# Attention loop of the decoder layer: score units split into two halves in the shared plan, and the value products moved one step later between the halves

A Trainium2 kernel in raw Bass, reviewed for correctness before it was run.

## The reference

~~~python
import numpy as np
import jax
import jax.numpy as jnp
def _softmax(x, axis=-1):
    return jax.nn.softmax(x, axis=axis)
def _gelu(x):
    return jax.nn.gelu(x, approximate=True)
def _silu(x):
    return jax.nn.silu(x)
def _sigmoid(x):
    return jax.nn.sigmoid(x)
def _layernorm(x, axis=-1, eps=1e-05):
    m = jnp.mean(x, axis=axis, keepdims=True)
    v = jnp.var(x, axis=axis, keepdims=True)
    return (x - m) / jnp.sqrt(v + eps)
def _scatter_add(tgt, idx, src, axis=0):
    return tgt.at[idx].add(src)
def _segment_sum(src, seg, n):
    return jax.ops.segment_sum(src, seg, n)
kernel_name = 'mk_decoder_preln_d1_seqx_r4_db1b48'
def setup_inputs(seed: int=0):
    np.random.seed(seed)
    _w = jnp.asarray
    def _rec_inputs():
        import jax
        import jax.numpy as jnp
        _rk = jax.random.key(seed)
        x = 6.313e-05 + 0.9998 * jax.random.normal(jax.random.fold_in(_rk, 1), (4, 1024, 256), jnp.float32)
        _lenS = 1024 - jax.random.randint(jax.random.fold_in(_rk, 7), (4,), 0, max(1, 1024 // 4) + 1, jnp.int32)
        _lenS2 = 77 - jax.random.randint(jax.random.fold_in(_rk, 8), (4,), 0, max(1, 77 // 4) + 1, jnp.int32)
        _ctx_1024P = jax.random.normal(jax.random.fold_in(_rk, 11), (4, 16, 256), jnp.float32)
        _ctx_1024c = jax.random.dirichlet(jax.random.fold_in(_rk, 511), 0.3 * jnp.ones((16,), jnp.float32), (4, 77))
        _ctx_1024t = jnp.einsum('bsk,bkd->bsd', _ctx_1024c, _ctx_1024P)
        _ctx_1024t = _ctx_1024t * jax.lax.rsqrt(jnp.mean(jnp.square(_ctx_1024t)) + 1e-12) * 0.953939
        ctx_1024 = -0.000214406 + 1.00034 * (_ctx_1024t + 0.3 * jax.random.normal(jax.random.fold_in(_rk, 611), (4, 77, 256), jnp.float32))
        return (x, ctx_1024)
    x, ctx_1024 = _rec_inputs()
    def _L0_attn_setup():
        import jax, jax.numpy as jnp
        import numpy as np
        EPS = 1e-05
        NUM_HEADS = 16
        FEATURE_DIM = 16
        CHUNK = 64
        def _phi(x):
            f = x.shape[-1]
            return (x[..., :, None] * x[..., None, :]).reshape(*x.shape[:-1], f * f)
        key = jax.random.key(seed)
        ks = jax.random.split(key, 5)
        b, l, d = (4, 512, 256)
        h, f = (NUM_HEADS, FEATURE_DIM)
        hd = d // h
        scale = 0.02
        return {'hidden_states': jax.random.normal(ks[0], (b, l, d), jnp.float32), 'Wq': jax.random.normal(ks[1], (d, h * f), jnp.float32) * scale, 'Wk': jax.random.normal(ks[2], (d, h * f), jnp.float32) * scale, 'Wv': jax.random.normal(ks[3], (d, h * hd), jnp.float32) * scale, 'Wo': jax.random.normal(ks[4], (h * hd, d), jnp.float32) * scale}
    _L0_attn_all = _L0_attn_setup()
    _L0_attn_in = {k: v for k, v in _L0_attn_all.items() if k in ('Wq', 'Wk', 'Wv', 'Wo')}
    del _L0_attn_all
    def _L0_xattn_setup():
        import jax, jax.numpy as jnp
        import numpy as np
        from jax import lax
        BIG = jnp.float32(1e+30)
        def _pairwise_euclidean(a, b):
            aa = jnp.sum(a * a, axis=-1)[:, None]
            bb = jnp.sum(b * b, axis=-1)[None, :]
            ab = a @ b.T
            return jnp.sqrt(jnp.maximum(aa + bb - 2.0 * ab, 0.0))
        def _dtw_cost(D):
            row0 = jnp.cumsum(D[0])
            def row_step(prev_row, d_row):
                first = d_row[0] + prev_row[0]
                def col_step(left, inp):
                    d_ij, up, diag = inp
                    r = d_ij + jnp.minimum(jnp.minimum(up, left), diag)
                    return (r, r)
                _, rest = lax.scan(col_step, first, (d_row[1:], prev_row[1:], prev_row[:-1]))
                row = jnp.concatenate([first[None], rest])
                return (row, row)
            _, rows = lax.scan(row_step, row0, D[1:])
            return jnp.concatenate([row0[None], rows], axis=0)
        def _backtrack(R, T1, T2):
            L = T1 + T2 - 1
            def step(carry, _):
                i, j, done = carry
                valid = jnp.logical_not(done)
                cd = jnp.where((i > 0) & (j > 0), R[jnp.maximum(i - 1, 0), jnp.maximum(j - 1, 0)], BIG)
                cu = jnp.where(i > 0, R[jnp.maximum(i - 1, 0), j], BIG)
                cl = jnp.where(j > 0, R[i, jnp.maximum(j - 1, 0)], BIG)
                choice = jnp.argmin(jnp.stack([cd, cu, cl]))
                ni = jnp.where(choice <= 1, i - 1, i)
                nj = jnp.where((choice == 0) | (choice == 2), j - 1, j)
                at_origin = (i == 0) & (j == 0)
                ni = jnp.where(at_origin, 0, ni)
                nj = jnp.where(at_origin, 0, nj)
                return ((ni, nj, done | at_origin), (i, j, valid))
            init = (jnp.int32(T1 - 1), jnp.int32(T2 - 1), jnp.bool_(False))
            _, (i_idx, j_idx, valid) = lax.scan(step, init, None, length=L)
            return (i_idx, j_idx, valid)
        def _align_one(small, large):
            T_small, d = small.shape
            T_large = large.shape[0]
            D = _pairwise_euclidean(small, large)
            R = _dtw_cost(D)
            i_idx, j_idx, valid = _backtrack(R, T_small, T_large)
            contrib = small[i_idx] * valid[:, None].astype(small.dtype)
            expanded = jnp.zeros((T_large, d), dtype=small.dtype).at[j_idx].add(contrib)
            return expanded
        key = jax.random.key(seed)
        k1, k2 = jax.random.split(key)
        teacher = jax.random.normal(k1, (16, 100, 256), dtype=jnp.float32)
        student = jax.random.normal(k2, (16, 150, 256), dtype=jnp.float32)
        return {'teacher_features': teacher, 'student_features': student}
    _L0_xattn_all = _L0_xattn_setup()
    _L0_xattn_in = {k: v for k, v in _L0_xattn_all.items() if k in ()}
    del _L0_xattn_all
    def _L0_ffn_setup():
        import jax, jax.numpy as jnp
        import numpy as np
        D_MODEL = 256
        EXPANSION = 4
        D_HIDDEN = D_MODEL * EXPANSION
        NUM_STAGES = int(np.log2(D_HIDDEN))
        def butterfly(y, weights, dim):
            lead = y.shape[:-1]
            for stage in range(weights.shape[0]):
                s = 2 ** stage
                nb = dim // (2 * s)
                yr = y.reshape(*lead, nb, 2, s)
                a = yr[..., 0, :]
                b = yr[..., 1, :]
                w = weights[stage].reshape(nb, s, 2, 2)
                na = w[..., 0, 0] * a + w[..., 0, 1] * b
                nb2 = w[..., 1, 0] * a + w[..., 1, 1] * b
                y = jnp.stack([na, nb2], axis=-2).reshape(*lead, dim)
            return y
        key = jax.random.key(seed)
        ks = jax.random.split(key, 6)
        B, S = (4, 512)
        x = jax.random.normal(ks[0], (B, S, D_MODEL), jnp.float32)
        W_exp = jax.random.normal(ks[1], (D_MODEL, D_HIDDEN), jnp.float32) * 0.02
        b_exp = jnp.zeros((D_HIDDEN,), jnp.float32)
        up_weights = jax.random.normal(ks[2], (NUM_STAGES, D_HIDDEN // 2, 2, 2), jnp.float32) * 0.02
        up_bias = jnp.zeros((D_HIDDEN,), jnp.float32)
        down_weights = jax.random.normal(ks[3], (NUM_STAGES, D_HIDDEN // 2, 2, 2), jnp.float32) * 0.02
        W_con = jax.random.normal(ks[4], (D_HIDDEN, D_MODEL), jnp.float32) * 0.02
        b_con = jnp.zeros((D_MODEL,), jnp.float32)
        down_bias = jnp.zeros((D_MODEL,), jnp.float32)
        return dict(x=x, W_exp=W_exp, b_exp=b_exp, up_weights=up_weights, up_bias=up_bias, down_weights=down_weights, W_con=W_con, b_con=b_con, down_bias=down_bias)
    _L0_ffn_all = _L0_ffn_setup()
    _L0_ffn_in = {k: v for k, v in _L0_ffn_all.items() if k in ('W_exp', 'b_exp', 'up_weights', 'up_bias', 'down_weights', 'W_con', 'b_con', 'down_bias')}
    del _L0_ffn_all
    return {'x': x, 'ctx_1024': ctx_1024, 'L0_attn_Wq': _L0_attn_in['Wq'], 'L0_attn_Wk': _L0_attn_in['Wk'], 'L0_attn_Wv': _L0_attn_in['Wv'], 'L0_attn_Wo': _L0_attn_in['Wo'], 'L0_ffn_W_exp': _L0_ffn_in['W_exp'], 'L0_ffn_b_exp': _L0_ffn_in['b_exp'], 'L0_ffn_up_weights': _L0_ffn_in['up_weights'], 'L0_ffn_up_bias': _L0_ffn_in['up_bias'], 'L0_ffn_down_weights': _L0_ffn_in['down_weights'], 'L0_ffn_W_con': _L0_ffn_in['W_con'], 'L0_ffn_b_con': _L0_ffn_in['b_con'], 'L0_ffn_down_bias': _L0_ffn_in['down_bias']}
def reference(x, ctx_1024, L0_attn_Wq, L0_attn_Wk, L0_attn_Wv, L0_attn_Wo, L0_ffn_W_exp, L0_ffn_b_exp, L0_ffn_up_weights, L0_ffn_up_bias, L0_ffn_down_weights, L0_ffn_W_con, L0_ffn_b_con, L0_ffn_down_bias):
    import jax
    import jax.numpy as jnp
    def _L0_attn_ref(hidden_states, Wq, Wk, Wv, Wo):
        import jax, jax.numpy as jnp
        import numpy as np
        EPS = 1e-05
        NUM_HEADS = 16
        FEATURE_DIM = 16
        CHUNK = 64
        def _phi(x):
            f = x.shape[-1]
            return (x[..., :, None] * x[..., None, :]).reshape(*x.shape[:-1], f * f)
        b, l, d = hidden_states.shape
        h, f = (NUM_HEADS, FEATURE_DIM)
        hd = d // h
        q = (hidden_states @ Wq).reshape(b, l, h, f).transpose(0, 2, 1, 3)
        k = (hidden_states @ Wk).reshape(b, l, h, f).transpose(0, 2, 1, 3)
        v = (hidden_states @ Wv).reshape(b, l, h, hd).transpose(0, 2, 1, 3)
        q = q * f ** (-0.5)
        n = l // CHUNK
        qc = q.reshape(b, h, n, CHUNK, f)
        kc = k.reshape(b, h, n, CHUNK, f)
        vc = v.reshape(b, h, n, CHUNK, hd)
        phi_q = _phi(qc)
        phi_k = _phi(kc)
        mask = jnp.tril(jnp.ones((CHUNK, CHUNK), dtype=q.dtype))
        def step(carry, inp):
            S, z = carry
            pq, pk, qi, ki, vi = inp
            inter_o = jnp.einsum('bhcf,bhfd->bhcd', pq, S)
            inter_z = jnp.einsum('bhcf,bhf->bhc', pq, z)
            A = jnp.einsum('bhcf,bhsf->bhcs', qi, ki) ** 2 * mask
            intra_o = jnp.einsum('bhcs,bhsd->bhcd', A, vi)
            intra_z = A.sum(-1)
            o = (inter_o + intra_o) / (inter_z + intra_z + EPS)[..., None]
            S = S + jnp.einsum('bhcf,bhcd->bhfd', pk, vi)
            z = z + pk.sum(2)
            return ((S, z), o)
        f2 = f * f
        S0 = jnp.zeros((b, h, f2, hd), q.dtype)
        z0 = jnp.zeros((b, h, f2), q.dtype)
        xs = (jnp.moveaxis(phi_q, 2, 0), jnp.moveaxis(phi_k, 2, 0), jnp.moveaxis(qc, 2, 0), jnp.moveaxis(kc, 2, 0), jnp.moveaxis(vc, 2, 0))
        _, o = jax.lax.scan(step, (S0, z0), xs)
        o = jnp.moveaxis(o, 0, 2).reshape(b, h, l, hd)
        o = o.transpose(0, 2, 1, 3).reshape(b, l, h * hd)
        return o @ Wo
    def _L0_xattn_ref(teacher_features, student_features):
        import jax, jax.numpy as jnp
        import numpy as np
        from jax import lax
        BIG = jnp.float32(1e+30)
        def _pairwise_euclidean(a, b):
            aa = jnp.sum(a * a, axis=-1)[:, None]
            bb = jnp.sum(b * b, axis=-1)[None, :]
            ab = a @ b.T
            return jnp.sqrt(jnp.maximum(aa + bb - 2.0 * ab, 0.0))
        def _dtw_cost(D):
            row0 = jnp.cumsum(D[0])
            def row_step(prev_row, d_row):
                first = d_row[0] + prev_row[0]
                def col_step(left, inp):
                    d_ij, up, diag = inp
                    r = d_ij + jnp.minimum(jnp.minimum(up, left), diag)
                    return (r, r)
                _, rest = lax.scan(col_step, first, (d_row[1:], prev_row[1:], prev_row[:-1]))
                row = jnp.concatenate([first[None], rest])
                return (row, row)
            _, rows = lax.scan(row_step, row0, D[1:])
            return jnp.concatenate([row0[None], rows], axis=0)
        def _backtrack(R, T1, T2):
            L = T1 + T2 - 1
            def step(carry, _):
                i, j, done = carry
                valid = jnp.logical_not(done)
                cd = jnp.where((i > 0) & (j > 0), R[jnp.maximum(i - 1, 0), jnp.maximum(j - 1, 0)], BIG)
                cu = jnp.where(i > 0, R[jnp.maximum(i - 1, 0), j], BIG)
                cl = jnp.where(j > 0, R[i, jnp.maximum(j - 1, 0)], BIG)
                choice = jnp.argmin(jnp.stack([cd, cu, cl]))
                ni = jnp.where(choice <= 1, i - 1, i)
                nj = jnp.where((choice == 0) | (choice == 2), j - 1, j)
                at_origin = (i == 0) & (j == 0)
                ni = jnp.where(at_origin, 0, ni)
                nj = jnp.where(at_origin, 0, nj)
                return ((ni, nj, done | at_origin), (i, j, valid))
            init = (jnp.int32(T1 - 1), jnp.int32(T2 - 1), jnp.bool_(False))
            _, (i_idx, j_idx, valid) = lax.scan(step, init, None, length=L)
            return (i_idx, j_idx, valid)
        def _align_one(small, large):
            T_small, d = small.shape
            T_large = large.shape[0]
            D = _pairwise_euclidean(small, large)
            R = _dtw_cost(D)
            i_idx, j_idx, valid = _backtrack(R, T_small, T_large)
            contrib = small[i_idx] * valid[:, None].astype(small.dtype)
            expanded = jnp.zeros((T_large, d), dtype=small.dtype).at[j_idx].add(contrib)
            return expanded
        return jax.vmap(_align_one)(teacher_features, student_features)
    def _L0_ffn_ref(x, W_exp, b_exp, up_weights, up_bias, down_weights, W_con, b_con, down_bias):
        import jax, jax.numpy as jnp
        import numpy as np
        D_MODEL = 256
        EXPANSION = 4
        D_HIDDEN = D_MODEL * EXPANSION
        NUM_STAGES = int(np.log2(D_HIDDEN))
        def butterfly(y, weights, dim):
            lead = y.shape[:-1]
            for stage in range(weights.shape[0]):
                s = 2 ** stage
                nb = dim // (2 * s)
                yr = y.reshape(*lead, nb, 2, s)
                a = yr[..., 0, :]
                b = yr[..., 1, :]
                w = weights[stage].reshape(nb, s, 2, 2)
                na = w[..., 0, 0] * a + w[..., 0, 1] * b
                nb2 = w[..., 1, 0] * a + w[..., 1, 1] * b
                y = jnp.stack([na, nb2], axis=-2).reshape(*lead, dim)
            return y
        h = jnp.einsum('bsd,dh->bsh', x, W_exp) + b_exp
        h = butterfly(h, up_weights, D_HIDDEN)
        h = jax.nn.gelu(h + up_bias, approximate=False)
        h = butterfly(h, down_weights, D_HIDDEN)
        y = jnp.einsum('bsh,hd->bsd', h, W_con) + b_con
        return y + down_bias
    x = x + _L0_attn_ref(_layernorm(x, axis=-1), L0_attn_Wq, L0_attn_Wk, L0_attn_Wv, L0_attn_Wo)
    x = x + _L0_xattn_ref(ctx_1024, _layernorm(x, axis=-1))
    x = x + _L0_ffn_ref(_layernorm(x, axis=-1), L0_ffn_W_exp, L0_ffn_b_exp, L0_ffn_up_weights, L0_ffn_up_bias, L0_ffn_down_weights, L0_ffn_W_con, L0_ffn_b_con, L0_ffn_down_bias)
    return x
_drawn_inputs = setup_inputs
def setup_inputs(seed=0):
    import zlib
    import numpy as np
    out = dict(_drawn_inputs(seed))
    spreads = {'L0_ffn_b_exp': (0.0, 0.1),
     'L0_ffn_up_bias': (0.0, 0.1),
     'L0_ffn_b_con': (0.0, 0.1),
     'L0_ffn_down_bias': (0.0, 0.1)}
    factors = {'L0_attn_Wq': 7.132, 'L0_attn_Wk': 6.892, 'L0_attn_Wv': 5.319, 'L0_attn_Wo': 5.216}
    for name, (base, spread) in spreads.items():
        noise = np.random.default_rng([zlib.crc32(name.encode()), seed]).standard_normal(out[name].shape)
        drawn = base * np.exp(spread * noise) if base else spread * noise
        out[name] = jnp.asarray(drawn.astype(out[name].dtype))
    for name, factor in factors.items():
        out[name] = (out[name] * factor).astype(out[name].dtype)
    return out
~~~

## The kernel before

This version passed the check below.

Parts that the change does not touch are left out, as marked.

~~~python
from contextlib import ExitStack
import concourse.bass as bass
from concourse import mybir
F32 = mybir.dt.float32
BF16 = mybir.dt.bfloat16
ALU = mybir.AluOpType
ACT = mybir.ActivationFunctionType
AX = mybir.AxisListType
P = 128
B, L, D = 4, 1024, 256
NH, HD = 16, 16
S = 77
HID = 1024
KD = D // P
TT = L // P
HALF = 512
HT = HID // P
NG = 4
GH = NH // NG
PARTS = 3
Q_PART = [0, 0, 0, 1, 1, 2]
K_PART = [0, 1, 2, 0, 1, 0]
STACK = len(Q_PART) * HD
LN_EPS, Z_EPS = 1e-5, 1e-5
W_BLK = 16
CB = L // W_BLK
T = S + W_BLK - 1
BIG = 1e30
N_STAGE = 10
DC = D + 1
CH, GRP, RING = 23, 4, 8
CP = CB + 2
def attention_steps():
    return [(g, qc, kt) for g in range(NG) for qc in range(L // HALF) for kt in range((qc + 1) * HALF // P)]
def norm_units(kind, b):
    return ([("stats", kind, b, i) for i in range(4)] + [("variance", kind, b), ("rstd", kind, b)]
            + [("normal", kind, b, i) for i in range(4)])
def spread(parts, fill):
    plan = []
    for n, units in enumerate(parts):
        plan += units + fill[n * len(fill) // len(parts):(n + 1) * len(fill) // len(parts)]
    return plan
def make_plan():
    ns = len(attention_steps())
    front = lambda b: norm_units("x", b) + [("turn_x", b, i) for i in range(4)] + [("qk", b, i) for i in range(8)]
    back = lambda b: norm_units("student", b) + [("turn_s", b, i) for i in range(4)] + [("dist", b, i) for i in range(2)]
    values = lambda b: [("value", b, i) for i in range(TT // 2)]
    warp = [("warp_start",)] + [("forward", t) for t in range(T)] + [("moves",)] + [("backward", t) for t in reversed(range(T))]
    ready = lambda b: ([("along", b, i) for i in range(TT // 2)] + norm_units("ffn", b)
                       + [("turn_f", b, i) for i in range(4)])
    plan = [("context", b) for b in range(B)] + [("w_exp", i) for i in range(4)]
    plan += front(0) + values(0) + [("scores", 0, 0)]
    for b in range(B):
        steps = [([("scores", b, n + 1)] if n + 1 < ns else []) + [("products", b, n)] for n in range(ns)]
        last = b + 1 == B
        fill = (back(b - 1) if b else []) + ([("w1", i) for i in range(4)] + [("bias",)] if last else front(b + 1))
        plan += steps[0] + spread(steps[1:-3], fill) + sum(steps[-3:], [])
        if not last:
            plan += values(b + 1) + [("scores", b + 1, 0)]
        plan += [("wo", b, i) for i in range(TT // 2)]
    plan += back(B - 1) + warp + ready(0)
    for b in range(B):
        plan += [("hidden", b, 0, m) for m in range(HT)]
        plan += spread([[("hidden", b, 1, m)] for m in range(HT)], ready(b + 1) if b + 1 < B else [])
        plan += [("out", b, i) for i in range(TT // 2)]
    return plan
ITEM_KINDS = ("context", "w_exp", "turn_x", "qk", "value", "wo", "turn_s", "dist", "w1", "along", "turn_f", "out")
def layer(nc, x, ctx_in, Wq, Wk, Wv, Wo, W_exp, b_exp, up_w, up_b, down_w, W_con, b_con, down_b, out):
    steps = attention_steps()
    NS = len(steps)
    diag = [n for n, (g, qc, kt) in enumerate(steps) if kt * P >= qc * HALF]
    last_of = [n for n, (g, qc, kt) in enumerate(steps) if (kt + 1) * P == (qc + 1) * HALF]
    NO = len(last_of)
    def span(n):
        g, qc, kt = steps[n]
        q0 = max(qc * HALF, kt * P)
        return q0, (qc + 1) * HALF - q0
    plan = make_plan()
    item_of = {u: k for k, u in enumerate(u for u in plan if u[0] in ITEM_KINDS)}
    norm_of = {u[1:3]: k for k, u in enumerate(u for u in plan if u[0] == "variance")}
    def made(*unit):
        return item_of[unit] + 1
    def bank(*unit):
        return item_of[unit] % 2
    qk_dram = nc.dram_tensor("qk_parts", (B, 2, PARTS, D, L), BF16, kind="Internal").ap()
    dist_dram = nc.dram_tensor("dist", (B, W_BLK * (T + 1) * CB), F32, kind="Internal").ap()
    path_dram = nc.dram_tensor("path", (B, W_BLK * (T + 1) * CB), BF16, kind="Internal").ap()
    def by_step(dram, b):
        return dram[b, 0:W_BLK * T * CB].rearrange("(w t c) -> w t c", w=W_BLK, t=T)
    def by_row(dram, b):
        return dram[b].rearrange("(w t c) -> t w c", w=W_BLK, t=T + 1)[0:S]
    mix_dram = nc.dram_tensor("mix", (HID, DC), F32, kind="Internal").ap()
    with ExitStack() as ctx:
        def sb(name, shape, dt=F32):
            return ctx.enter_context(nc.sbuf_tensor(name, shape, dt))
        def sem(name):
            return ctx.enter_context(nc.semaphore(name))
        X = sb("X", [P, B, TT, D])
        CTX = sb("CTX", [S, B, D])
        CTXT = sb("CTXT", [P, B, KD, S])
        AA = sb("AA", [S, B])
        IDENT = sb("IDENT", [P, P])
        ONES = sb("ONES", [P, S])
        MASK = sb("MASK", [P, P])
        WQKV = sb("WQKV", [P, KD, 3 * D])
        WOP = sb("WOP", [P, 2, D])
        BIAS = sb("BIAS", [P, D])
        BIAS2 = sb("BIAS2", [P, D])
        UPB = sb("UPB", [P, HT])
        BEFF = sb("BEFF", [P, HT])
        BEXP = sb("BEXP", [P, 8])
        ZT = sb("ZT", [P, HALF // 32])
        MIXA = sb("MIXA", [P, 8, DC])
        MIXT = sb("MIXT", [P, 4, DC])
        W1R = sb("W1R", [P, 8, DC])
        W2E = sb("W2E", [P, HT, DC])
        COEF = sb("COEF", [P, 2 * N_STAGE, 4, 4])
        STATS = sb("STATS", [P, TT, 6])
        MV = sb("MV", [P, TT, 2])
        VE = sb("VE", [P, TT])
        SD = sb("SD", [P, TT])
        RS = sb("RS", [P, TT])
        CORNER = sb("CORNER", [P, 1])
        START = sb("START", [P, 1])
        MOVE = sb("MOVE", [P, CB + 1], BF16)
        ENTER = sb("ENTER", [P, CB], BF16)
        FIRST = sb("FIRST", [P, CB + 1], BF16)
        XX = sb("XX", [P, TT * D + KD * L])
        XN = XX[:, 0:TT * D].rearrange("p (t d) -> p t d", t=TT)
        XNT = XX[:, TT * D:TT * D + KD * L].rearrange("p (k t) -> p k t", k=KD)
        ARENA = sb("ARENA", [P, ARENA_WORDS])
        at = [0]
        def view(words, dt=F32):
            a = ARENA[:, at[0]:at[0] + words]
            at[0] += words
            assert at[0] <= ARENA_WORDS, at[0]
            return a if dt == F32 else a.bitcast(dt)
        def view_back():
            return (view(KD * L).rearrange("p (k t) -> p k t", k=KD), view(KD * L).rearrange("p (k t) -> p k t", k=KD),
                    view(L), view(L))
        QP = view(2 * 2 * PARTS * L // 2, BF16).rearrange("p (m s c t) -> p m s c t", m=2, s=2, c=PARTS)
        at[0] = 0
        BACK = [view_back()] * (B - 1)
        R1 = ARENA[:, at[0]:at[0] + HALF]
        ROWS = view((RING + 1) * (CB + 1)).rearrange("p (t c) -> p t c", t=RING + 1)
        MINS = view(RING * CB).rearrange("p (t c) -> p t c", t=RING)
        UPM = view(GRP * CB // 2, BF16).rearrange("p (t c) -> p t c", t=GRP)
        warp_end = at[0]
        at[0] = 0
        DSK = view(2 * CH * CB).rearrange("p (u t c) -> p u t c", u=2, t=CH)
        CODE = view((T + 1) * CP // 2, BF16).rearrange("p (t c) -> p t c", t=T + 1)
        LEFT = XX[:, 0:T * CP // 2].bitcast(BF16).rearrange("p (t c) -> p t c", t=T)
        at[0] = warp_end
        QST = view(2 * GH * L // 2, BF16).rearrange("p (u j t) -> p u j t", u=2, j=GH)
        KST = view(2 * GH * L // 2, BF16).rearrange("p (u j t) -> p u j t", u=2, j=GH)
        V1 = view(TT * NH * 32).rearrange("p (t h e) -> p t h e", t=TT, h=NH)
        A = view(2 * GH * HALF).rearrange("p (u j q) -> p u j q", u=2, j=GH)
        ONT = view(2 * L).rearrange("p (g t) -> p g t", g=2)
        TR = view(HALF).rearrange("p (t e) -> p t e", e=32)
        TB = view(2 * HALF).rearrange("p (q t e) -> p q t e", q=2, e=32)
        ZERO = TB.rearrange("p q t e -> p (q t e)")[:, 0:W_BLK * (T + 1) * CB // P]
        WE = A
        at[0] = warp_end
        BACK = BACK + [view_back()]
        XN_LAST = view(TT * D).rearrange("p (t d) -> p t d", t=TT)
        at[0] = warp_end
        HGE = view(2 * HT * HALF).rearrange("p (u m t) -> p u m t", u=2, m=HT)
        OUTB = view(2 * 2 * D).rearrange("p (u t d) -> p u t d", u=2, t=2)
        XFT = [XNT, view(KD * L).rearrange("p (k t) -> p k t", k=KD)]
        XB = view(TT * D).rearrange("p (t d) -> p t d", t=TT)
        PT = view(B * L)[0:S].rearrange("p (b t) -> p b t", b=B)
        W1E = MIXA.rearrange("p r d -> p (r d)")[:, 0:KD * HID].rearrange("p (k h) -> p k h", k=KD)
        psS = ctx.enter_context(nc.psum_tensor("psS", [P, 2, 2, HALF], F32))
        psO = ctx.enter_context(nc.psum_tensor("psO", [P, 2, HALF], F32))
        psW = ctx.enter_context(nc.psum_tensor("psW", [P, 2, HALF], F32))
# ... lines 176 to 191 left out
        s_stack = [sem("s_stack_even"), sem("s_stack_odd")]
        s_qk = sem("s_qk")
        s_sq = sem("s_sq")
        s_mask = sem("s_mask")
        s_av = sem("s_av")
        s_o_read = sem("s_o_read")
        s_ont = sem("s_ont")
# ... lines 199 to 220 left out
        LAYOUT = {"A": (P, 1), "C": (16, 8), "D": (2, 64), "B": (1, P)}
        UP = [("A", [0, 1, 2]), ("C", [3, 4, 5]), ("D", [6, 7, 8]), ("B", [9])]
        DOWN = [(name, list(reversed(stages))) for name, stages in reversed(UP)]
        LOWBIT = {"A": 0, "C": 3, "D": 6, "B": 7}
# ... lines 225 to 235 left out
        def _(sp):
# ... lines 237 to 246 left out
            sp.dma_start(BIAS2[:], down_b.rearrange("(a n) -> a n", a=1).to_broadcast([P, D])).then_inc(s_bias_in, 16)
            sp.dma_start(UPB[:], up_b.rearrange("(m p) -> p m", p=P), allow_slow_non_contiguous=True).then_inc(s_bias_in, 16)
            def parts_out(b, m):
                for i in range(2):
# ... lines 251 to 254 left out
            def stack_in(b, g):
                if b * NG + g >= 2:
                    sp.wait_ge(s_qk, (b * NG + g - 1) * 2 * NS // NG)
                for slot in range(len(Q_PART)):
                    rows = slice(slot * HD, (slot + 1) * HD)
                    for i, (dst, part) in enumerate(((QST, Q_PART), (KST, K_PART))):
                        src = qk_dram[b, i, part[slot]].rearrange("(g j d) t -> g d j t", g=NG, j=GH)[g]
                        sp.dma_start(dst[rows, g % 2], src).then_inc(s_stack[g % 2], 16)
            def dist_out(b):
# ... lines 264 to 304 left out
        def _(pool):
# ... lines 306 to 340 left out
            load(BEXP[:], b_exp.rearrange("(p r) -> p r", r=8))
            def butterfly(plan, which, dst, width):
                for k, (name, stages) in enumerate(plan):
                    if k:
                        mixed()
                        for p0, n, v in pieces(plan[k - 1][0], mix_dram[:, 0:width], 8):
                            load(v, dst[p0:p0 + n, :, 0:width])
                        loaded()
# ... lines 349 to 354 left out
                    for st in stages:
# ... lines 356 to 362 left out
                        for o in range(2):
                            own = cf[:, 3 * o].unsqueeze(3).to_broadcast(shape)
                            other = cf[:, (1 + o) if which == 0 else (2 - o)].unsqueeze(3).to_broadcast(shape)
                            mixed()
                            mix(pool.tensor_tensor(out=new[:, o], in0=old[:, o], in1=own, op=ALU.mult))
# ... lines 368 to 378 left out
            pool.wait_ge(s_coef[1], 16 * N_COEF)
            butterfly(DOWN, 1, W2E, D)
            mixed()
            for p0, n, v in pieces("A", mix_dram[:, 0:D], 8):
                load(v, W2E[p0:p0 + n, :, 0:D])
            loaded()
            for p0, n, v in pieces("B", mix_dram[:, 0:D], 8):
                load(W2E[p0:p0 + n, :, 0:D], v)
            loaded()
            assert (n_mix[0], n_dma[0]) == (N_MIX, N_MIX_DMA), (n_mix, n_dma)
            def distances(k, b):
                pool.dma_start(DSK[32 * b:32 * b + W_BLK, k % 2],
                               by_step(dist_dram, b)[:, k * CH:(k + 1) * CH]).then_inc(s_dsk_in[k % 2], 16)
            for b in range(B - 1):
                pool.wait_ge(s_dist_out[b], 16)
            pool.memset(DSK, 0.0).then_inc(s_dsk0, 1)
            pool.wait_ge(s_dsk0, 1)
            for k in range(2):
                for b in range(B - 1):
                    distances(k, b)
            pool.wait_ge(s_dist_out[B - 1], 16)
            for k in range(2):
                distances(k, B - 1)
            for k in range(2, T // CH):
                pool.wait_ge(s_row, (k - 1) * CH + 1)
                for b in range(B):
                    distances(k, b)
            pool.wait_ge(s_path_out, 16 * 2 * B)
            for b in range(B):
                pool.dma_start(PT[:, b].rearrange("p (w c) -> p w c", w=W_BLK), by_row(path_dram, b)).then_inc(s_pt_in[b], 16)
        @block.scalar
        def _(act):
            for u in plan:
                kind = u[0]
                if kind == "variance":
                    act.wait_ge(s_var, norm_of[u[1:]] + 1)
                    nc.scalar.activation(SD[:], VE[:], ACT.Sqrt).then_inc(s_sd, 1)
                elif kind == "qk":
                    _, b, i = u
                    m, s, h = i // 4, (i // 2) % 2, i % 2
                    if i == 0 and b >= 2:
                        act.wait_ge(s_dist_out[b - 2], 16)
                    act.wait_ge(s_ready, made(*u))
                    nc.scalar.activation(QP[:, m, s, 0, h * HALF:(h + 1) * HALF], psW[:, bank(*u)], ACT.Copy,
                                         scale=0.25 if s == 0 else 1.0).then_inc(s_part1, 1)
                elif kind == "scores":
                    _, b, n = u
                    q0, N = span(n)
                    G = b * NS + n
                    for a in range(2):
                        act.wait_ge(s_qk, 2 * G + a + 1)
                        if G >= 2 and a == 0:
                            act.wait_ge(s_av, G - 1)
                        nc.scalar.activation(A[:, G % 2, 2 * a:2 * a + 2, 0:N], psS[:, a, :, 0:N],
                                             ACT.Square).then_inc(s_sq, 1)
                elif kind == "turn_s":
                    _, b, i = u
                    h, k = i // 2, i % 2
                    act.wait_ge(s_free, made(*u))
                    SNT, SQT = BACK[b][0:2]
                    nc.scalar.activation(SQT[:, k, h * HALF:(h + 1) * HALF], SNT[:, k, h * HALF:(h + 1) * HALF],
                                         ACT.Square).then_inc(s_sqt, 1)
                elif kind == "dist":
                    _, b, h = u
                    act.wait_ge(s_free, made(*u))
                    DSQ, DN = BACK[b][2:4]
                    nc.scalar.activation(DN[0:S, h * HALF:(h + 1) * HALF], DSQ[0:S, h * HALF:(h + 1) * HALF],
                                         ACT.Sqrt).then_inc(s_dn, 1)
                elif kind == "hidden":
                    _, b, h, m = u
                    n = h * HT + m
                    if m == 0 and b == 0:
                        act.wait_ge(s_dist_out[B - 1], 16)
                    if m == 0 and b:
                        act.wait_ge(s_ready, made("out", b - 1, 2 * h + 1))
                    act.wait_ge(s_hid, b * 2 * HT + n + 1)
                    nc.scalar.activation(HGE[:, h, m], psS[:, (n % 4) // 2, n % 2], ACT.Gelu,
                                         bias=BEFF[:, m:m + 1]).then_inc(s_gelu, 1)
        @block.vector
        def _(dve):
            n_vec = [0]
            def vec(ins):
                ins.then_inc(s_vec, 1)
                n_vec[0] += 1
            def settled():
                dve.wait_ge(s_vec, n_vec[0])
            nc.vector.memset(V1[:, :, :, HD:32], 1.0).then_inc(s_ones, 1)
            dve.wait_ge(s_ctx_in, 16)
            sqc = ONT.rearrange("p g t -> p (g t)")[0:S, 0:B * D].rearrange("p (b d) -> p b d", b=B)
            vec(nc.vector.tensor_tensor(out=sqc, in0=CTX[:], in1=CTX[:], op=ALU.mult))
            settled()
            vec(nc.vector.tensor_reduce(AA[:], sqc, axis=AX.X, op=ALU.add))
            dve.wait_ge(s_bias_in, 48)
            vec(nc.vector.tensor_tensor(out=BIAS[:], in0=BIAS[:], in1=BIAS2[:], op=ALU.add))
            def mask(b, n):
                dve.wait_ge(s_sq, 2 * (b * NS + n) + 2)
                blk = A[:, (b * NS + n) % 2, :, 0:P]
                nc.vector.tensor_tensor(out=blk, in0=blk, in1=MASK[:].unsqueeze(1).to_broadcast([P, GH, P]),
                                        op=ALU.mult).then_inc(s_mask, 1)
            def heads_out(b, n):
                g, qc, kt = steps[n]
                o = b * NO + last_of.index(n)
                if (b, n) == (0, last_of[0]):
                    dve.wait_ge(s_zero, 16 * B)
                dve.wait_ge(s_av, b * NS + n + 1)
                nc.vector.transpose(TR.rearrange("p t e -> p (t e)"), psO[:, o % 2]).then_inc(s_o_read, 1)
                dve.wait_ge(s_o_read, o + 1)
# ... lines 486 to 501 left out
            def find_moves(g, part):
                r, rows = g * GRP % RING, slice(g * GRP, (g + 1) * GRP)
                if part == 0:
                    if g and r == 0:
                        nc.vector.tensor_copy(ROWS[:, 0], ROWS[:, RING]).then_inc(s_ring, 1)
                        dve.wait_ge(s_ring, g * GRP // RING)
# ... lines 508 to 516 left out
            def forward(t):
                above = ROWS[:, (t - 1) % RING + 1 if t else 0]
                row, least = ROWS[:, t % RING + 1], MINS[:, t % RING]
                if t % CH == 0:
# ... lines 521 to 542 left out
            def backward(t):
                n = T - 1 - t
                below, row = CODE[:, t + 2] if t + 1 < T else FIRST[:], CODE[:, t + 1]
                dve.wait_ge(s_mark, n + 1)
                nc.vector.scalar_tensor_tensor(out=MOVE[:], in0=row[:, 0:CB + 1], scalar=1.0, in1=below[:, 0:CB + 1],
# ... lines 548 to 555 left out
            for u in plan:
                kind = u[0]
                if kind in ITEM_KINDS and kind != "qk":
                    dve.wait_ge(s_ready, made(*u))
                    got = psW[:, bank(*u)]
# ... lines 561 to 566 left out
                elif kind == "stats":
                    _, what, b, i = u
                    if what == "x" and i == 0:
                        dve.wait_ge(s_x_in, 16 * (b + 1))
                    if what == "student" and i == 0:
                        dve.wait_ge(s_free, made("wo", b, TT // 2 - 1))
                    if what == "ffn" and i == 0:
                        dve.wait_ge(s_free, made("along", b, TT // 2 - 1))
                    for t in (2 * i, 2 * i + 1):
# ... lines 576 to 578 left out
                    settled()
                    for t in range(TT):
                        ins = nc.vector.bn_aggr(MV[:, t], STATS[:, t])
                    vec(ins)
                    settled()
                    nc.vector.tensor_scalar(VE[:], MV[:, :, 1], LN_EPS, None, ALU.add).then_inc(s_var, 1)
                elif kind == "rstd":
                    dve.wait_ge(s_sd, norm_of[u[1:]] + 1)
                    vec(nc.vector.reciprocal(RS[:], SD[:]))
                    settled()
                elif kind == "normal":
                    _, what, b, i = u
                    for t in (2 * i, 2 * i + 1):
                        dst = XN_LAST if (what, b) == ("student", B - 1) else XN
                        ins = nc.vector.tensor_scalar(dst[:, t], X[:, b, t], MV[:, t, 0:1], RS[:, t:t + 1],
                                                      ALU.subtract, ALU.mult)
                    ins.then_inc(s_xn, 1)
                elif kind in ("turn_x", "turn_s", "turn_f"):
                    _, b, i = u
                    h, k = i // 2, i % 2
                    if kind == "turn_s" and i == 0 and b + 1 < B:
                        dve.wait_ge(s_parts_out, 64 * (b + 2))
                    dst = {"turn_x": XNT, "turn_s": BACK[b][0], "turn_f": XFT[b % 2]}[kind]
                    nc.vector.tensor_copy(dst[:, k, h * HALF:(h + 1) * HALF], got).then_inc(s_free, 1)
                elif kind == "qk":
                    _, b, i = u
                    m, s, h = i // 4, (i // 2) % 2, i % 2
                    if i == 0 and b >= 2:
                        dve.wait_ge(s_dist_out[b - 2], 16)
                    part = [QP[:, m, s, c, h * HALF:(h + 1) * HALF] for c in range(PARTS)]
                    dve.wait_ge(s_part1, b * 8 + i + 1)
                    if b or i:
                        dve.wait_ge(s_split, b * 8 + i)
                    nc.vector.scalar_tensor_tensor(out=R1, in0=psW[:, bank(*u)], scalar=0.25 if s == 0 else 1.0,
                                                   in1=part[0], op0=ALU.mult, op1=ALU.subtract).then_inc(s_free, 1)
                    dve.wait_ge(s_free, made(*u))
                    vec(nc.vector.tensor_copy(part[1], R1))
                    settled()
                    nc.vector.tensor_tensor(out=part[2], in0=R1, in1=part[1], op=ALU.subtract).then_inc(s_split, 1)
                elif kind == "value":
                    _, b, i = u
                    for j in range(2):
                        ins = nc.vector.tensor_copy(V1[:, 2 * i + j, :, 0:HD],
                                                    got[:, j * D:(j + 1) * D].rearrange("p (h e) -> p h e", h=NH))
                    ins.then_inc(s_free, 1)
                elif kind == "scores":
                    if u[2] in diag:
                        mask(*u[1:])
                elif kind == "products":
                    if u[2] in last_of:
                        heads_out(*u[1:])
                elif kind in ("wo", "along"):
                    _, b, i = u
                    xs = X[:, b, 2 * i:2 * i + 2]
                    nc.vector.tensor_tensor(out=xs, in0=xs, in1=got.rearrange("p (t d) -> p t d", t=2),
                                            op=ALU.add).then_inc(s_free, 1)
                elif kind == "dist":
                    _, b, h = u
                    DSQ = BACK[b][2]
                    nc.vector.tensor_scalar(DSQ[0:S, h * HALF:(h + 1) * HALF], got[0:S], AA[:, b:b + 1], 0.0,
                                            ALU.add, ALU.max).then_inc(s_free, 1)
                elif kind == "w1":
                    h, k = u[1] // 2, u[1] % 2
                    nc.vector.tensor_copy(W1E[:, k, h * HALF:(h + 1) * HALF], got).then_inc(s_free, 1)
                elif kind == "bias":
                    vec(nc.vector.tensor_tensor(out=BEFF[:], in0=UPB[:], in1=W1R[:, :, D], op=ALU.add))
                elif kind == "warp_start":
                    warp_start()
                elif kind == "forward":
                    forward(*u[1:])
                elif kind == "moves":
                    moves()
                elif kind == "backward":
                    backward(*u[1:])
                elif kind == "out":
                    _, b, i = u
                    if i == 0:
                        if b:
                            dve.wait_ge(s_free, made("out", b - 1, TT // 2 - 1))
                        vec(nc.vector.tensor_tensor(out=XB, in0=X[:, b], in1=BIAS[:].unsqueeze(1).to_broadcast([P, TT, D]),
                                                    op=ALU.add))
                        settled()
                    if b or i >= 2:
                        dve.wait_ge(s_out[i % 2], 16 * (b * TT // 4 + i // 2))
                    nc.vector.tensor_tensor(out=OUTB[:, i % 2], in0=XB[:, 2 * i:2 * i + 2],
                                            in1=got.rearrange("p (t d) -> p t d", t=2), op=ALU.add).then_inc(s_free, 1)
        @block.tensor
        def _(pe):
            pe.wait_ge(s_const, N_CONST)
            pe.wait_ge(s_ctx_in, 16)
            pe.wait_ge(s_ones, 1)
            we = WE.rearrange("p u j q -> p (u j q)")[:, 0:KD * HID].rearrange("p (k c r) -> p k r c", k=KD, r=8)
            def scores(b, n):
                g, qc, kt = steps[n]
                q0, N = span(n)
                G = b * NS + n
                if n % (NS // NG) == 0:
                    pe.wait_ge(s_stack[g % 2], 16 * 2 * len(Q_PART) * (2 * b + g // 2 + 1))
                for a in range(2):
                    if G:
                        pe.wait_ge(s_sq, 2 * G + a - 1)
                    for j in range(2):
                        ins = nc.tensor.matmul(psS[:, a, j, 0:N], KST[0:STACK, g % 2, 2 * a + j, kt * P:(kt + 1) * P],
                                               QST[0:STACK, g % 2, 2 * a + j, q0:q0 + N], start=True, stop=True)
                    ins.then_inc(s_qk, 1)
            def products(b, n):
                g, qc, kt = steps[n]
                q0, N = span(n)
                G = b * NS + n
                o = b * NO + 2 * g + qc
                if n == 0:
                    pe.wait_ge(s_free, made("value", b, TT // 2 - 1))
                pe.wait_ge(s_sq, 2 * G + 2)
                if n in diag:
                    pe.wait_ge(s_mask, b * len(diag) + diag.index(n) + 1)
                if kt == 0 and o >= 2:
                    pe.wait_ge(s_o_read, o - 1)
                for j in range(GH):
                    ins = nc.tensor.matmul(psO[32 * j:32 * j + 32, o % 2, q0 - qc * HALF:q0 - qc * HALF + N],
                                           V1[:, kt, GH * g + j], A[:, G % 2, j, 0:N],
                                           start=kt == 0, stop=n in last_of)
                ins.then_inc(s_av, 1)
            for u in plan:
                kind = u[0]
                if kind in ITEM_KINDS:
                    if item_of[u] >= 2:
                        pe.wait_ge(s_free, item_of[u] - 1)
                    W = psW[:, bank(*u)]
                if kind == "context":
                    for k in range(KD):
                        ins = nc.tensor.transpose(W[:, k * S:(k + 1) * S], CTX[:, u[1], k * P:(k + 1) * P], IDENT[0:S, 0:S])
                elif kind == "w_exp":
                    if u[1] == 0:
                        pe.wait_ge(s_we_in, 16)
                    for r in range(2):
                        for k in range(KD):
                            o = r * D + k * P
                            ins = nc.tensor.transpose(W[:, o:o + P], we[:, k, 2 * u[1] + r], IDENT[:])
                elif kind in ("turn_x", "turn_s", "turn_f"):
                    _, b, i = u
                    h, k = i // 2, i % 2
                    what = {"turn_x": "x", "turn_s": "student", "turn_f": "ffn"}[kind]
                    pe.wait_ge(s_xn, 4 * norm_of[what, b] + 2 * h + 2)
                    src = XN_LAST if (what, b) == ("student", B - 1) else XN
                    for t in range(4):
                        ins = nc.tensor.transpose(W[:, t * P:(t + 1) * P], src[:, 4 * h + t, k * P:(k + 1) * P], IDENT[:])
                elif kind == "qk":
                    _, b, i = u
                    m, s, h = i // 4, (i // 2) % 2, i % 2
                    if i == 0:
                        pe.wait_ge(s_free, made("turn_x", b, 3))
                        if b == 0:
                            pe.wait_ge(s_w_in, 16 * (3 + 2 * GH))
                    for k in range(KD):
                        ins = nc.tensor.matmul(W, WQKV[:, k, s * D + m * P:s * D + (m + 1) * P],
                                               XNT[:, k, h * HALF:(h + 1) * HALF], start=k == 0, stop=k == KD - 1)
                elif kind == "value":
                    _, b, i = u
                    for j in range(2):
                        t = 2 * i + j
                        for k in range(KD):
                            ins = nc.tensor.matmul(W[:, j * D:(j + 1) * D], XNT[:, k, t * P:(t + 1) * P],
                                                   WQKV[:, k, 2 * D:3 * D], start=k == 0, stop=k == KD - 1)
                elif kind == "scores":
                    scores(*u[1:])
                elif kind == "products":
                    products(*u[1:])
                elif kind == "wo":
                    _, b, i = u
                    pe.wait_ge(s_ont, 4 * b + 3 + i // 2)
                    for j in range(2):
                        t = 2 * i + j
                        for g in range(2):
                            ins = nc.tensor.matmul(W[:, j * D:(j + 1) * D], ONT[:, g, t * P:(t + 1) * P], WOP[:, g],
                                                   start=g == 0, stop=g == 1)
                elif kind == "dist":
                    _, b, h = u
                    cols = slice(h * HALF, (h + 1) * HALF)
                    pe.wait_ge(s_free, made("turn_s", b, 2 * h + 1))
                    SNT, SQT = BACK[b][0:2]
                    for k in range(KD):
                        nc.tensor.matmul(W[0:S], CTXT[:, b, k], SNT[:, k, cols], start=k == 0, stop=False)
                    pe.wait_ge(s_sqt, b * 4 + 2 * h + 2)
                    for k in range(KD):
                        ins = nc.tensor.matmul(W[0:S], ONES[:], SQT[:, k, cols], start=False, stop=k == KD - 1)
                elif kind == "w1":
                    h, k = u[1] // 2, u[1] % 2
                    if u[1] == 0:
                        pe.wait_ge(s_mix, N_MIX)
                        pe.wait_ge(s_mix_dma, N_MIX_DMA)
                    for r in range(4):
                        ins = nc.tensor.transpose(W[:, r * P:(r + 1) * P], W1R[:, 4 * h + r, k * P:(k + 1) * P], IDENT[:])
                elif kind == "along":
                    _, b, i = u
                    if i == 0:
                        pe.wait_ge(s_pt_in[b], 16)
                    for j in range(2):
                        t = 2 * i + j
                        ins = nc.tensor.matmul(W[:, j * D:(j + 1) * D], PT[:, b, t * P:(t + 1) * P], CTX[:, b],
                                               start=True, stop=True)
                elif kind == "hidden":
                    _, b, h, m = u
                    n = h * HT + m
                    if m == 0:
                        pe.wait_ge(s_free, made("turn_f", b, 2 * h + 1))
                    if b or n >= 4:
                        pe.wait_ge(s_gelu, b * 2 * HT + n - 3)
                    for k in range(KD):
                        ins = nc.tensor.matmul(psS[:, (n % 4) // 2, n % 2], W1E[:, k, m * P:(m + 1) * P],
                                               XFT[b % 2][:, k, h * HALF:(h + 1) * HALF], start=k == 0, stop=k == KD - 1)
                    ins.then_inc(s_hid, 1)
                elif kind == "out":
                    _, b, i = u
                    h = i // 2
                    pe.wait_ge(s_gelu, b * 2 * HT + (h + 1) * HT)
                    for j in range(2):
                        c = (2 * (i % 2) + j) * P
                        for m in range(HT):
                            ins = nc.tensor.matmul(W[:, j * D:(j + 1) * D], HGE[:, h, m, c:c + P], W2E[:, m, 0:D],
                                                   start=m == 0, stop=m == HT - 1)
                if kind in ITEM_KINDS:
                    ins.then_inc(s_ready, 1)
N_CONST = 6 + 2 + 2 * B
ARENA_WORDS = 27430
N_MIX = 1 + 2 * N_STAGE * 6
N_MIX_DMA = 16 * (1 + 2 * ((1 + 8) + (8 + 2) + (2 + 1)) + 1 + 2)
N_COEF = 3 * 1 + 3 * 8 + 3 * 2 + 1
FROM_LEFT = [W_BLK] + list(range(W_BLK - 1)) + list(range(W_BLK, 32))
FROM_RIGHT = list(range(1, 32)) + [31]
_INS = ['x', 'ctx_1024', 'L0_attn_Wq', 'L0_attn_Wk', 'L0_attn_Wv', 'L0_attn_Wo', 'L0_ffn_W_exp', 'L0_ffn_b_exp',
        'L0_ffn_up_weights', 'L0_ffn_up_bias', 'L0_ffn_down_weights', 'L0_ffn_W_con', 'L0_ffn_b_con', 'L0_ffn_down_bias']
def kernel(**inputs):
# ... lines 811 to 815 left out
    for name in _INS:
        a = np.ascontiguousarray(inputs[name])
        arrays[f"in_{name}"] = a
        args.append(nc.dram_tensor(f"in_{name}", a.shape, mybir.dt.from_np(a.dtype), kind="ExternalInput").ap())
    args.append(nc.dram_tensor("out_0", (B, L, D), F32, kind="ExternalOutput").ap())
# ... lines 821 to 824 left out
~~~

## The change

The attention inner loop is software-pipelined more deeply. Each `("scores", b, n)` unit becomes two units, one per pair of heads, and the products of step n-1 are issued between the two score halves of step n+1. TensorE then has matmul work to run while ScalarE squares the other half of the scores, so it waits less on the square. The buffers stay as they are: two slots of `A`, two halves of `psS` and two banks of `psO`.

~~~diff
--- before.py
+++ after.py
@@ -44,20 +44,22 @@
     ns = len(attention_steps())
     front = lambda b: norm_units("x", b) + [("turn_x", b, i) for i in range(4)] + [("qk", b, i) for i in range(8)]
     back = lambda b: norm_units("student", b) + [("turn_s", b, i) for i in range(4)] + [("dist", b, i) for i in range(2)]
     values = lambda b: [("value", b, i) for i in range(TT // 2)]
+    both = lambda b: [("scores", b, 0, a) for a in range(2)]
     warp = [("warp_start",)] + [("forward", t) for t in range(T)] + [("moves",)] + [("backward", t) for t in reversed(range(T))]
     ready = lambda b: ([("along", b, i) for i in range(TT // 2)] + norm_units("ffn", b)
                        + [("turn_f", b, i) for i in range(4)])
     plan = [("context", b) for b in range(B)] + [("w_exp", i) for i in range(4)]
-    plan += front(0) + values(0) + [("scores", 0, 0)]
+    plan += front(0) + values(0) + both(0)
     for b in range(B):
-        steps = [([("scores", b, n + 1)] if n + 1 < ns else []) + [("products", b, n)] for n in range(ns)]
+        steps = [([("scores", b, n + 1, 0)] if n + 1 < ns else []) + ([("products", b, n - 1)] if n else [])
+                 + ([("scores", b, n + 1, 1)] if n + 1 < ns else []) for n in range(ns)] + [[("products", b, ns - 1)]]
         last = b + 1 == B
         fill = (back(b - 1) if b else []) + ([("w1", i) for i in range(4)] + [("bias",)] if last else front(b + 1))
         plan += steps[0] + spread(steps[1:-3], fill) + sum(steps[-3:], [])
         if not last:
-            plan += values(b + 1) + [("scores", b + 1, 0)]
+            plan += values(b + 1) + both(b + 1)
         plan += [("wo", b, i) for i in range(TT // 2)]
     plan += back(B - 1) + warp + ready(0)
     for b in range(B):
         plan += [("hidden", b, 0, m) for m in range(HT)]
@@ -421,17 +423,15 @@
                     act.wait_ge(s_ready, made(*u))
                     nc.scalar.activation(QP[:, m, s, 0, h * HALF:(h + 1) * HALF], psW[:, bank(*u)], ACT.Copy,
                                          scale=0.25 if s == 0 else 1.0).then_inc(s_part1, 1)
                 elif kind == "scores":
-                    _, b, n = u
+                    _, b, n, a = u
                     q0, N = span(n)
                     G = b * NS + n
-                    for a in range(2):
-                        act.wait_ge(s_qk, 2 * G + a + 1)
-                        if G >= 2 and a == 0:
-                            act.wait_ge(s_av, G - 1)
-                        nc.scalar.activation(A[:, G % 2, 2 * a:2 * a + 2, 0:N], psS[:, a, :, 0:N],
-                                             ACT.Square).then_inc(s_sq, 1)
+                    act.wait_ge(s_qk, 2 * G + a + 1)
+                    if G >= 2 and a == 0:
+                        act.wait_ge(s_av, G - 1)
+                    nc.scalar.activation(A[:, G % 2, 2 * a:2 * a + 2, 0:N], psS[:, a, :, 0:N], ACT.Square).then_inc(s_sq, 1)
                 elif kind == "turn_s":
                     _, b, i = u
                     h, k = i // 2, i % 2
                     act.wait_ge(s_free, made(*u))
@@ -621,10 +621,10 @@
                         ins = nc.vector.tensor_copy(V1[:, 2 * i + j, :, 0:HD],
                                                     got[:, j * D:(j + 1) * D].rearrange("p (h e) -> p h e", h=NH))
                     ins.then_inc(s_free, 1)
                 elif kind == "scores":
-                    if u[2] in diag:
-                        mask(*u[1:])
+                    if u[2] in diag and u[3]:
+                        mask(*u[1:3])
                 elif kind == "products":
                     if u[2] in last_of:
                         heads_out(*u[1:])
                 elif kind in ("wo", "along"):
@@ -667,21 +667,20 @@
             pe.wait_ge(s_const, N_CONST)
             pe.wait_ge(s_ctx_in, 16)
             pe.wait_ge(s_ones, 1)
             we = WE.rearrange("p u j q -> p (u j q)")[:, 0:KD * HID].rearrange("p (k c r) -> p k r c", k=KD, r=8)
-            def scores(b, n):
+            def scores(b, n, a):
                 g, qc, kt = steps[n]
                 q0, N = span(n)
                 G = b * NS + n
-                if n % (NS // NG) == 0:
+                if n % (NS // NG) == 0 and a == 0:
                     pe.wait_ge(s_stack[g % 2], 16 * 2 * len(Q_PART) * (2 * b + g // 2 + 1))
-                for a in range(2):
-                    if G:
-                        pe.wait_ge(s_sq, 2 * G + a - 1)
-                    for j in range(2):
-                        ins = nc.tensor.matmul(psS[:, a, j, 0:N], KST[0:STACK, g % 2, 2 * a + j, kt * P:(kt + 1) * P],
-                                               QST[0:STACK, g % 2, 2 * a + j, q0:q0 + N], start=True, stop=True)
-                    ins.then_inc(s_qk, 1)
+                if G:
+                    pe.wait_ge(s_sq, 2 * G + a - 1)
+                for j in range(2):
+                    ins = nc.tensor.matmul(psS[:, a, j, 0:N], KST[0:STACK, g % 2, 2 * a + j, kt * P:(kt + 1) * P],
+                                           QST[0:STACK, g % 2, 2 * a + j, q0:q0 + N], start=True, stop=True)
+                ins.then_inc(s_qk, 1)
             def products(b, n):
                 g, qc, kt = steps[n]
                 q0, N = span(n)
                 G = b * NS + n
~~~

## The check

The check is the build for the chip, then a run in the instruction-level simulator with its race detector on. The run must end, and the outputs must be finite and agree with the reference within bounds. The ways it can end:

A. it passes
B. a data race: two accesses to the same memory (SBUF, PSUM or DRAM) that nothing orders, a PSUM bank conflict among them
C. a semaphore race: a wait that different increments can meet, or an increment or clear that is not ordered with a wait and can change what the wait sees
D. deadlock or hang: instructions wait on each other for ever, whether the build finds the cycle, the simulator stops, or the run times out
E. NaN or inf turns up in an output or on the way
F. wrong values: finite, but they differ from the reference by more than the check allows
G. a read of memory that was never written or still holds another tile's data, or an access out of bounds
H. the build refuses the kernel: no space, an operand or instruction that the hardware rules do not allow, or a check of the builder such as low-precision accumulation
I. the chip stops the program with an error

## The review, before the run

**Plan coverage.** `ns` is 48. `both(b)` emits step 0. Steps n = 0..46 emit `scores(n+1, 0)` and `scores(n+1, 1)`. Products 0..46 come from n = 1..47, and the appended list gives product 47. PE order is S(0,0), S(0,1), S(1,0), S(1,1), S(2,0), P0, S(2,1), S(3,0), P1, and so on, ending S(47,0), P45, S(47,1), P46, P47. Each unit appears once. `ITEM_KINDS` holds neither scores nor products and fill order is unchanged, so `item_of`, `bank` and the `s_free`/`s_ready` counts stand.

**psS.** PE writes half `a` after `pe.wait_ge(s_sq, 2 * G + a - 1)`. ScalarE's square (G-1, a) is number 2(G-1)+a+1 = 2G+a-1, exactly the last reader. ScalarE waits `s_qk` at 2G+a+1, and PE still increments in (G, a) order. Safe.

**A.** Square (G,0) waits `s_av >= G-1`, which is P(G-2), the last reader of slot G%2. P(G-2) now follows S(G,0) in the plan, so a cycle was looked for. P(G-2) needs `s_sq >= 2G-2`, its mask and an older `s_o_read`, all earlier in the plan. Apart from its stacks at a group's first step, S(G,0) needs only square (G-1,0). Fill goes between steps, never between S(G,0) and P(G-2). At a batch edge, S(b+1,0,0) and S(b+1,1,0) need P(b,46) and P(b,47), both already issued. No cycle.

**Mask.** `u[2] in diag and u[3]` runs it once per diagonal step, after `s_sq >= 2G+2`. `mask(*u[1:3])` passes (b, n). The count in `s_mask` therefore still matches `diag.index(n) + 1`. P(n) comes a full step later in PE order.

**psO.** The first matmul of group o waits `s_o_read >= o-1`. The transpose waits `s_av >= b*NS+n+1`. Products keep their order, so `start`/`stop` and the per-quadrant accumulation are as before. Score matmuls between products go to other banks.

**V1.** `value(b+1)` matmuls follow P47 on PE. The Trainium skill's TensorE page says matmuls complete in program order, so `s_ready` for a value item implies that the products have finished reading V1. P(b,0) still waits for the last value copy.

**QST/KST.** The `s_stack` wait is on a == 0 only, and a == 1 follows it on the same queue. `stack_in` waits `(b*NG+g-1)*24` scores, and `s_qk` still makes 24 per group.

**DVE.** `heads_out(n-1)` now precedes `mask(n+1)`; the two touch disjoint buffers. `n_vec` is counted at emission, so `settled()` follows the new order.

**Numerics, shapes and space.** The matmul operands, tiles and dtypes are identical.

**Least trusted place: fill positions against the SP queue.** `steps` has grown from 48 to 49 lists, so `spread` sees 45 parts instead of 44. In batches 1 and 2, `dist(b-1, 1)` still lands after `steps[19]`.

In batch 3 the fill has 21 units and `dist(2, 1)` is the sixteenth. Before, 16·44/21 = 33.5 put it after `steps[34]`, ahead of S(36). Now 16·45/21 = 34.3 puts it after `steps[35]`, behind S(36,0). S(36,0) opens group 3 and needs `stack_in(3, 3)`.

If SP issued `dist_out(2)` between `stack_in(3, 2)` and `stack_in(3, 3)`, PE and SP would wait on each other for ever. The SP sequence is not shown. The old plan already required `stack_in(3, 2)` before `dist_out(2)`, because S(24) came long before that distance unit. In batch 3, issuing all of the batch's stacks before the previous batch's distances is the natural order, since the last of them becomes eligible after S(23) and they feed the critical path. No other SP event crosses a group boundary: `parts_out(1, 0)` moves from after `steps[36]` to after `steps[37]`, behind S(36) both times.

Chances: A 0.78, B 0.04, C 0.02, D 0.12, E 0.005, F 0.015, G 0.005, H 0.01, I 0.005.

Forecast: A

## The result

The version passed the check.

## Which parts matter

Each of these was run through the same check:

- the change without its part at lines 425 to 433 (from `_, b, n = u`) of the kernel before: was refused by the build ("ValueError: too many values to unpack (expected 3) /   line 822, in kernel: layer(nc, *args) /   line 411, in layer: @block.scalar")

## Why

Three engine queues walk the same plan, and the change keeps every buffer and every count while moving products one step later. The version passed, so no wait hung and the race detector found no unordered access.

**Slots of `A`.** Square (G,0) writes slot G%2, last read by products G-2. The line `act.wait_ge(s_av, G - 1)` orders them. Products G-2 now stand behind scores (G,0) in the plan, so ScalarE waits for something later in plan order. This does not close a cycle:

- On TensorE, step G-1 is scores (G,0), products G-2, scores (G,1).
- Scores (G,0) wait for square (G-1,0), through `pe.wait_ge(s_sq, 2 * G + a - 1)`, and at a group's first step also for its stacks, which are treated below.
- Square (G-1,0) needs products G-3, issued one step earlier.
- Products G-2 need squares, a mask and an `s_o_read` value that all come from earlier units.

One more step of lag would have broken it (not run). With products n-2 behind scores (n+1,0) on TensorE, scores (n+1,0) would wait for square (n,0). That square would wait for `s_av` at n-1, which products n-2 raise. TensorE could not reach them, so both engines would stop.

**Halves of `psS`.** Square (G-1,a) is increment 2(G-1)+a+1 = 2G+a-1 of `s_sq`, exactly the value that TensorE awaits before it writes half `a` again. Each half keeps its own guard, so the products can stand between the halves.

**Mask.** `if u[2] in diag and u[3]:` runs the mask once per diagonal step, so `diag.index(n) + 1` still matches `s_mask`. Without `and u[3]` the mask would run twice (not run). For step 0 the products' wait for 1 would be met by the first mask, while the second still rewrites the same part of `A`. That is a race.

On VectorE, masks and heads-outs keep their relative order: in the old plan too, the heads-out of step n-1 came before the mask of n+1. They wait for products n-1, which need no later mask, so this order does not block. What changed there is where the fill falls between them.

**Stacks.** `if n % (NS // NG) == 0 and a == 0:` keeps one wait per group, and the second half follows on the same queue. `s_qk` still gains 24 per group, which is what `stack_in` counts.

**Batch edge.** Products 46 and 47 of a batch are issued before the next batch's step 0, so both slots of `A` get their release. The `value` matmuls follow product 47 on TensorE, before VectorE overwrites `V1`.

**Fill positions.** `steps[1:-3]` grew from 44 to 45 lists. In batch 3, `dist(2, 1)` moved from after `steps[34]` to after `steps[35]`, so it now stands behind scores (36,0) on TensorE. Those scores open group 3 and wait for its stacks. If the SP queue put `dist_out(2)` before `stack_in(3, 3)`, SP would wait for the distance, and TensorE would wait for the stacks ahead of it. The run ended, so that order is excluded, provided `dist_out(2)` waits for its second half; both that wait and the SP order are in lines left out.

**What the evidence does not settle.** The run without the ScalarE part stopped at build with "ValueError: too many values to unpack (expected 3)". It shows that the four-field unit must be unpacked there and tests no ordering. No run removes a wait, and no run shows a time, so whether the deeper pipeline is faster is open.

## On a chip

The pass shows nothing of speed, and no run on a chip is shown. By the Trainium skill's PSUM page, a chip raises an error when two engines meet in one bank and quadrant; in the code each 512-column fp32 block fills a 2 KiB bank, and the waits above keep TensorE and the readers of `psS` and `psO` apart, so those waits are what a chip run would rest on.

## The review in hindsight

The forecast was right. The step that decided it was the search for a cycle behind "P(G-2) now follows S(G,0) in the plan": the review listed what products G-2 need, found it all earlier, and checked that scores (G,0) need only square (G-1,0), with the stacks taken separately. Exact counts for `psS` and `s_mask` closed the races.

It also found an effect outside the edited lines, the shift of `dist(2, 1)` past the opening of group 3. It kept 0.12 for a deadlock and named this its least trusted place, because the SP sequence is not printed. That was a fair reserve, and the pass closes it.

One step was inexact and thin. For VectorE it said that the heads-out of n-1 "now precedes" the mask of n+1, but the old plan had the same order: step n-1 ended with that heads-out and step n began with that mask. It added that "the two touch disjoint buffers", which answers a race but not a block in a queue. The missing sentence is that products n-1 need no mask later than that of n-1, which stands earlier on VectorE.

## What to carry to other kernels

When a software pipeline is deepened without more buffers, write out each engine's queue for a few steps and find the release that each overwrite waits for. It may stand later in the shared plan, but never behind a unit on the releasing engine that needs that overwrite, directly or through another queue. When a plan unit gains a field, update every engine that unpacks it, and keep once-per-step work on one of the split units so that the counts still match. Recompute where proportional filler lands when the number of steps changes.
